# A change to a kernel

A Trainium2 kernel in raw Bass. Each change is traced through the code before it is run; then its result is given, and at the end why.

## The inputs

The reference program's inputs, by name, type and shape:

~~~text
x: float32 [12500, 16]
src: int32 [412500]
dst: int32 [412500]
edge_attr_8: float32 [412500, 8]
edge_weight: float32 [412500]
L0_gnn_W1: float32 [32, 16]
L0_gnn_b1: float32 [32]
L0_gnn_W2: float32 [16, 32]
L0_gnn_b2: float32 [16]
L1_gnn_node_enc_w0: float32 [16, 64]
L1_gnn_node_enc_b0: float32 [64]
L1_gnn_node_enc_w1: float32 [64, 64]
L1_gnn_node_enc_b1: float32 [64]
L1_gnn_node_enc_g: float32 [64]
L1_gnn_node_enc_beta: float32 [64]
L1_gnn_edge_enc_w0: float32 [8, 64]
L1_gnn_edge_enc_b0: float32 [64]
L1_gnn_edge_enc_w1: float32 [64, 64]
L1_gnn_edge_enc_b1: float32 [64]
L1_gnn_edge_enc_g: float32 [64]
L1_gnn_edge_enc_beta: float32 [64]
L1_gnn_edge_blk_w0: float32 [2, 192, 64]
L1_gnn_edge_blk_b0: float32 [2, 64]
L1_gnn_edge_blk_w1: float32 [2, 64, 64]
L1_gnn_edge_blk_b1: float32 [2, 64]
L1_gnn_edge_blk_g: float32 [2, 64]
L1_gnn_edge_blk_beta: float32 [2, 64]
L1_gnn_node_blk_w0: float32 [2, 128, 64]
L1_gnn_node_blk_b0: float32 [2, 64]
L1_gnn_node_blk_w1: float32 [2, 64, 64]
L1_gnn_node_blk_b1: float32 [2, 64]
L1_gnn_node_blk_g: float32 [2, 64]
L1_gnn_node_blk_beta: float32 [2, 64]
L1_gnn_dec_w0: float32 [64, 64]
L1_gnn_dec_b0: float32 [64]
L1_gnn_dec_w1: float32 [64, 16]
L1_gnn_dec_b1: float32 [16]
~~~

## The kernel

This version passes the check below. Parts that the changes do not touch are left out, as marked.

~~~python
import itertools
import concourse.bass as bass
from concourse import mybir
from contextlib import ExitStack
F32, I32, BF16, F16 = mybir.dt.float32, mybir.dt.int32, mybir.dt.bfloat16, mybir.dt.float16
ACT = mybir.ActivationFunctionType
ALU = mybir.AluOpType
AX = mybir.AxisListType
N = 12500
E = 412500
C = 98
NP = 128 * C
G = 8
NIT = 404
NT = NIT * G
NIST = 403
NB = 26
NTP = 128 * NB
NTL = NT - (NB - 1) * 128
TABW = 258
EPS = 1e-5
MAGIC = 1597463007.0
XP = 3
GL, GN = 14, 7
ROUND = 12582912.0
SLOT_TILE = [(s // 2) + 4 * (s % 2) for s in range(G)]
TILE_SLOT = [SLOT_TILE.index(t) for t in range(G)]
def in_block(nc, progs):
    with nc.Block() as block:
        for e, go in progs.items():
            {"tensor": block.tensor, "vector": block.vector, "scalar": block.scalar,
             "gpsimd": block.gpsimd, "sync": block.sync}[e](go)
class Mark:
    def __init__(self, sem):
        self.sem, self.base = sem, 0
    def __call__(self, n):
        return self.sem, self.base + n
    def passed(self, n):
        self.base += n
def bc(ap, shape):
    return ap.to_broadcast(shape)
def build(nc, a, out):
    ctx = ExitStack()
    with ctx:
        def sbuf(c, name, shape, dt=F32):
            return c.enter_context(nc.sbuf_tensor(name, shape, dt))
        def dram(name, shape, dt=F32):
            return nc.dram_tensor(name, shape, dt, kind="Internal").ap()
        def mark(name):
            return Mark(ctx.enter_context(nc.semaphore(name)))
# ... lines 51 to 69 left out
        pair = [ctx.enter_context(nc.psum_tensor(f"pair{i}", [128, 1024], F32)) for i in range(3)]
        ps = [pair[i // 2][:, 512 * (i % 2):512 * (i % 2) + 512] for i in range(6)]
        psw = ctx.enter_context(nc.psum_tensor("psw", [128, 1024], F32))
# ... lines 73 to 114 left out
        NA = sbuf(ctx, "NA", [128, C, 128])
# ... lines 116 to 118 left out
        def lasts_ahead(F):
            E = {80: 16, 64: 20, 16: 24}[F]
            return E, ahead[:, 0:E * F].rearrange("p (q f) -> p q f", f=F)
        def warm(eng):
            eng.activation(wrm[:, 1:2], wrm[:, 0:1], ACT.Silu)
        def newton(eng, y, v, t, m):
            eng.tensor_scalar(t.bitcast(I32), v.bitcast(I32), 1, None, ALU.arith_shift_right)
            eng.drain()
            eng.tensor_scalar(y.bitcast(I32), t.bitcast(I32), -1.0, MAGIC, ALU.mult, ALU.add)
            for _ in range(3):
                eng.drain()
                eng.tensor_tensor(t, y, y, ALU.mult)
                eng.drain()
                eng.scalar_tensor_tensor(out=m, in0=t, scalar=-0.5, in1=v, op0=ALU.mult, op1=ALU.mult)
                eng.drain()
                last = eng.scalar_tensor_tensor(out=y, in0=m, scalar=1.5, in1=y, op0=ALU.add, op1=ALU.mult)
            return last
        def per(ap, n):
            return bc(ap.rearrange("p (q o) -> p q o", o=1), [128, n, 128])
# ... lines 138 to 142 left out
        def tables():
            with ExitStack() as c:
# ... lines 145 to 185 left out
                HIT, CUM, BEST, ROW, TI, GI, ZERO, CN, ES, CHAIN, CAR, TAB, SOLO = range(1, 14)
                P_HIST, P_OFF, P_ROW, P_COL = range(1, 5)
                G_IOTA, G_TRI = 6, 7
# ... lines 189 to 221 left out
                def act(eng):
                    eng.dma_start(bn[:, :], a["base_n"].partition_broadcast(2)).then_inc(d_ends.sem, 16)
                    eng.dma_start(ln[:, :], a["last_n"].partition_broadcast(2)).then_inc(d_ends.sem, 16)
                    eng.dma_start(wnat, a["ew_t"].rearrange("(p q) e -> p q e", p=128)).then_inc(d_ew.sem, 16)
# ... lines 226 to 339 left out
        def weights():
            with ExitStack() as c:
# ... lines 342 to 344 left out
                DC = 7
# ... lines 346 to 364 left out
                SPLITS = [(e_b1[i], b1t[i], 64, 8) for i in range(3)] + [(n_b1[i], b1t[3 + i], 64, 8) for i in range(3)] + [
# ... lines 366 to 372 left out
                def colv(v):
                    return v.rearrange("(p o) -> p o", o=1)
                def rowv(v):
                    return v.rearrange("(o f) -> o f", o=1)
# ... lines 377 to 384 left out
                N_SP, N_ACT, N_ZERO = 6 * 3 + 2 * 8, 4 + 2 + 12 + 4 + 4 + 8 + 5 + 12 + 1, 8
# ... lines 386 to 457 left out
                def pool(eng):
                    eng.memset(blank[:, :], 0.0).then_inc(g_blank.sem, 1)
                    for n in range(C // DC):
                        k = n % 3
                        if n >= 3:
                            eng.wait_ge(*v_gd(n - 2))
                        for q in range(DC):
                            eng.indirect_dma_start(
                                out=gd[k][:, q, :], out_offset=None, in_=tab_d,
                                in_offset=bass.IndirectOffsetOnAxis(ap=tidx[:, n * DC + q:n * DC + q + 1], axis=0)).then_inc(d_gd[k].sem, 16)
                def pe(eng):
                    eng.wait_ge(*d_w(16 * N_SP))
                    eng.wait_ge(*d_wa(16 * N_ACT))
                    for s in range(2):
                        pb = ps[4 + s][0:1, 0:64]
                        eng.matmul(pb, bct[0][:, :], w0t[s][0:64, :], start=True, stop=False)
                        if s:
                            eng.matmul(pb, bct[1][:, :], w0t[s][0:64, :], start=False, stop=False)
                        eng.matmul(pb, ones[0:1, 0:1], b0t[s][:, :], start=False, stop=True).then_inc(p_bias.sem, 1)
# ... lines 477 to 495 left out
                def diagonal(eng, dst, half):
                    eng.memset(dst[:, :], 0.0)
                    eng.drain()
                    eng.tensor_copy(dst[0:64, 0:64], half[0:64, :])
                    eng.tensor_copy(dst[64:128, 64:128], half[64:128, :])
                def split(eng, n):
                    _, left, W, times = SPLITS[n]
                    for k in range(3):
                        eng.drain()
                        eng.tensor_copy(third[n][k][:, :].rearrange("o (s f) -> o s f", s=times),
                                        bc(left[:, :].rearrange("o (s f) -> o s f", s=1), [1, times, W])).then_inc(v_third.sem, 1)
                        if k < 2:
                            eng.drain()
                            eng.tensor_tensor(rest[n][k][:, :], left[:, :], third[n][k][:, 0:W], ALU.subtract)
                            left = rest[n][k]
                def row_of(eng, to, node):
                    eng.tensor_scalar(to[:, :], node, 1.0 / GL, -(GL - 1) / (2.0 * GL), ALU.mult, ALU.add)
                    eng.drain()
                    eng.tensor_scalar(to[:, :], to[:, :], ROUND, None, ALU.add)
                    eng.drain()
                    eng.tensor_scalar(to[:, :], to[:, :], -ROUND, None, ALU.add)
                    eng.drain()
# ... lines 518 to 574 left out
        def drive(eng, step, tail):
            for j in range(19):
                step(j, j // 8, j % 8)
            with eng.Fori(2, (NIST - 3) // 8) as i:
                for b in range(3, 11):
                    step(i * 8 + b, i, b)
            for j in range(NIST, NIST + tail):
                step(j, j // 8, j % 8)
        def turns(k, d):
            return (NIST - k + d - 1) // d
        def stage(j, off):
            return not isinstance(j, int) or 0 <= j - off < NIST
        def done(eng, sem, j, off):
            v = j - (off - 1)
            if not isinstance(v, int) or v > 0:
                eng.wait_ge(sem.sem, v + sem.base)
        def landed(eng, sems, n, i, b, off):
            d = len(sems)
            gen = i * (8 // d) + (b - off) // d
            if not isinstance(gen, int) or gen >= 0:
                m = sems[(b - off) % d]
                eng.wait_ge(m.sem, (gen + 1) * (16 * n) + m.base)
        def halves(eng, m, j, off, n):
            v = (j - off) * 2 + n
            if not isinstance(v, int) or v > 0:
                eng.wait_ge(m.sem, v + m.base)
        def settle(eng, sem):
            eng.sem_inc(sem, 1)
        iow8 = bc(iow[:, :].rearrange("p (o e) -> p o e", o=1), [128, G, 128])
        def onehot(eng, P, columns, j):
            return eng.tensor_tensor(P[:, :, :], bc(columns.rearrange("p (o e) -> p o e", o=1), [128, G, 128]),
                                     bc(dlT[:, bass.ds(j * G, G)].rearrange("p (s o) -> p s o", o=1), [128, G, 128]),
                                     ALU.is_equal)
        L_BW, L_Z, L_PT, L_PRE = 2, 2, 3, 4
        v_p, p_seg, a_seg, a_h, p_pre, p_x, a_sq, v_ln, v_msg = [
            mark(f"e_{n}") for n in ("vp", "pseg", "aseg", "ah", "ppre", "px", "asq", "vln", "vmsg")]
        v_pt, p_rt, a_rt, v_sum, a_zr = [mark(f"e_{n}") for n in ("vpt", "prt", "art", "vsum", "azr")]
        p_u, v_red, v_tab = [mark(f"e_{n}") for n in ("pu", "vred", "vtab")]
        s_m = [ctx.enter_context(nc.semaphore(f"e_mark{b}")) for b in range(2)]
# ... lines 614 to 616 left out
        def edge_loop(tag, FG, table, seg_d, mlp=None, attr=False, expand=False, zsrc=None, zw=None, zout=None, ew2=None, counted=None, held=None, xp=0):
            L_GA = 2 if expand else 3
            L_LN, L_SEG = (6, 8) if mlp else (5, 6)
            L_ST = L_SUM = L_SEG + 1
            AHEAD = 3 if expand else 8 - L_LN
            GA = G - xp
            near = held is not None
            FS = (64 if mlp else 0) + (FG if ew2 is not None else 0)
            FM = FS - FG if ew2 is not None else 64
            SP_ = 128 if FS == 80 else FS
            seg_rows = seg_d.rearrange("w t f -> w (t f)")
            with ExitStack() as c:
                def many(name, shape, dt=F32, n=2):
                    return [sbuf(c, f"{tag}_{name}{b}", shape, dt) for b in range(n)]
                def landings(name, n):
                    return [Mark(c.enter_context(nc.semaphore(f"{tag}_{name}{b}"))) for b in range(n)]
                columns = psw[:, 512:640] if expand else ps[4][:, 0:128]
                L_DONE = L_SUM + 1 if mlp and zout is not None and not attr else L_ST
                ix = many("ix", [128, G], I32, n=8)
                gt = many("gt", [128, G, FG], n=8)
                thin = near and not mlp
                P = many("P", [128, G, 128], BF16 if thin else F32)
                R = many("R", [128, G, FS])
                sg = many("sg", [128, G * FS])
                if mlp:
                    hT, sq = many("hT", [128, 512]), many("sq", [128, G, 64])
                    ss, vv, yy, tt, mq = [sbuf(c, f"{tag}_{n}", [128, G]) for n in ("ss", "vv", "yy", "tt", "mq")]
                    summed = zout is not None and not attr
                    DZ = 8 if summed else 4
                    s_zt = s_z[0:DZ]
                    zt = many("z", [16 if attr else 128, 512], n=DZ)
                if expand:
                    Pt, dl = many("Pt", [128, G * 128], BF16), many("dl", [128, 2 * G * 128], BF16)
                    Bw = many("Bw", [128, G, 192], BF16, n=4)
                    s_bw = landings("bw", 4)
                if held is not None:
                    Oh, dl = many("Oh", [128, GN, xp * 128], BF16), many("dl", [128, 2 * xp * 128], F16)
                    part = [sbuf(c, f"{tag}_part{k}", [128, GN, FG, GL], BF16) for k in range(3)]
# ... lines 655 to 657 left out
                    rest = sbuf(c, f"{tag}_rest", [128, G, FG])
                if zout is not None:
                    rT = many("rT", [128, 512], n=4)
                if attr:
                    zr = sbuf(c, f"{tag}_zr", [128, G, 64])
                def near_out(k, t):
                    return pair[k][:, 512 * (t // 2) + 224 * (t % 2):512 * (t // 2) + 224 * (t % 2) + 224]
                def windows(eng, which, j, b, first):
                    k = (b - L_BW) % 4
                    done(eng, p_pre, j, L_BW + 4)
                    settle(eng, s_m[0])
                    _, at = nc.values_load_multi_w_load_instructions(
                        basei[0:1, bass.ds((j - L_BW) * G + first, 4)], engines=[which], min_val=0, max_val=N * 192,
                        skip_runtime_bounds_check_because="a tile's first dst is a node's number")
                    for t in range(4):
                        eng.dma_start(Bw[k][:, first + t, :], tb_f[bass.ds(at[t], 128 * 192)].rearrange("(p f) -> p f", f=192)
                                      ).then_inc(s_bw[k].sem, 16)
                def load_z(eng, j, b):
                    k = (b - L_Z) % DZ
                    if summed:
                        done(eng, v_sum, j, L_Z + DZ)
                    else:
                        done(eng, p_pre, j, L_Z + DZ)
                    settle(eng, s_m[0])
                    src = a["attr_t"] if attr else zsrc
                    eng.dma_start(zt[k][:, :], src[bass.ds(j - L_Z, 1), :, :].rearrange("o p n -> p (o n)")).then_inc(s_z[k].sem, 16)
                def sp(eng):
                    if held is not None:
                        eng.dma_start(seg64_d[:, NT - 96:NT, :], bc(none_d.rearrange("w (o f) -> w o f", o=1), [128, 96, 64])
                                      ).then_inc(s_blank.sem, 16)
                    def step(j, i, b):
                        if stage(j, 0) and expand and b % 2 == 0:
                            h = (b // 2) % 2
                            done(eng, v_pt, j, 3)
                            settle(eng, s_m[0])
                            eng.dma_start(dl[h][:, :], dl_d[bass.ds(j * (G * 128), 2 * G * 128)].partition_broadcast(128)
                                          ).then_inc(s_dl[h].sem, 16)
                        if stage(j, 0) and held is not None and b % 2 == 0:
                            h = (b // 2) % 2
                            done(eng, v_pt, j, 3)
                            settle(eng, s_m[0])
                            eng.dma_start(dl[h][:, :].rearrange("p (o e) -> p o e", o=2),
                                          hp_d[bass.ds(j, 2), (XP - xp) * 128:].partition_broadcast(128)).then_inc(s_dl[h].sem, 16)
                        if stage(j, L_Z) and attr:
                            load_z(eng, j, b)
                        if stage(j, L_BW) and expand:
                            windows(eng, mybir.EngineType.SP, j, b, 0)
                    drive(eng, step, L_BW if expand or attr else 0)
                    if held is not None:
                        eng.wait_ge(*s_blank(16))
                def pool(eng):
                    def step(j, i, b):
                        if stage(j, L_GA):
                            k = (b - L_GA) % 8
                            done(eng, v_ix, j, L_GA)
                            if stage(j, L_GA + 1) and mlp:
                                landed(eng, s_g, GA, i, b, L_GA + 1)
                            settle(eng, s_m[1])
                            for s in range(GA):
                                eng.indirect_dma_start(out=gt[k][:, s, :], out_offset=None, in_=table[:, :],
                                                       in_offset=bass.IndirectOffsetOnAxis(ap=ix[k][:, s:s + 1], axis=0),
                                                       ).then_inc(s_g[k].sem, 16)
                    drive(eng, step, L_GA)
                    E, early = lasts_ahead(FS)
                    for k in range(2):
                        eng.wait_ge(*s_so[k](16 * (E * 128 // G // 2)))
                    for q in range(E):
                        eng.indirect_dma_start(
                            out=early[:, q, :], out_offset=None, in_=seg_d.rearrange("w t f -> (w t) f"),
                            in_offset=bass.IndirectOffsetOnAxis(ap=lidx[:, q:q + 1], axis=0)).then_inc(s_last[q // 4].sem, 16)
                def dve(eng):
                    eng.tensor_copy(columns, iow[:, :])
                    for k in range(AHEAD):
                        eng.tensor_copy(ix[k][:, :], srcT[:, k * G:k * G + G]).then_inc(v_ix.sem, 1)
                    eng.drain()
                    if counted == 0:
                        eng.tensor_tensor(NA[:, :, 64:128], bc(cnt[:, :].rearrange("p (c o) -> p c o", o=1), [128, C, 64]),
                                          bc(e_be[0][:, :].rearrange("p (o f) -> p o f", o=1), [128, C, 64]), ALU.mult)
                    elif counted is not None:
                        for k in range(C):
                            eng.scalar_tensor_tensor(out=NA[:, k, 64:128], in0=e_be[counted][:, :], scalar=cnt[:, k:k + 1],
                                                     in1=NA[:, k, 64:128], op0=ALU.mult, op1=ALU.add)
                    if held is not None:
                        table_parts(eng)
                    def chosen(j, k, k8):
                        done(eng, p_u, j, L_LN)
                        for t in range(xp):
                            last = eng.scalar_tensor_tensor(
                                out=own[:, t, :, :], in0=bc(iow[:, 0:GL].rearrange("p (f l) -> p f l", f=1), [128, FG, GL]),
                                scalar=colT[:, bass.ds((j - L_LN) * XP + XP - xp + t, 1)],
                                in1=near_out(k, t).rearrange("p (f l) -> p f l", l=GL), op0=ALU.is_equal, op1=ALU.mult)
                        last.then_inc(v_red.sem, 1)
                        eng.drain()
                        eng.reduce_sum(gt[k8][:, GA:G, :], own[:, :, :, :], axis=AX.X)
                        eng.drain()
                    def message_parts(eng, k):
                        eng.tensor_copy(Rp[k][:, :, 0, :], R[k][:, :, :])
                        eng.drain()
                        eng.tensor_tensor(rest[:, :, :], R[k][:, :, :], Rp[k][:, :, 0, :], ALU.subtract)
                        eng.drain()
                        eng.tensor_copy(Rp[k][:, :, 1, :], rest[:, :, :])
                        eng.drain()
                        return eng.tensor_tensor(Rp[k][:, :, 2, :], rest[:, :, :], Rp[k][:, :, 1, :], ALU.subtract)
                    def indices(j, b):
                        eng.tensor_copy(ix[(b + AHEAD) % 8][:, :], srcT[:, bass.ds((j + AHEAD) * G, G)]).then_inc(v_ix.sem, 1)
                    def step(j, i, b):
                        if expand and (stage(j, 0) or stage(j, L_PT)):
                            done(eng, p_pre, j, L_PT + 2)
                            if stage(j, 0):
                                indices(j, b)
                        if mlp and summed and stage(j, L_SUM):
                            k, kz = (b - L_SUM) % 4, (b - L_SUM) % DZ
                            done(eng, p_rt, j, L_SUM)
                            landed(eng, s_ro, 1, i, b, L_SUM + 4)
                            eng.scalar_tensor_tensor(out=rT[k][:, :], in0=ps[5][:, :], scalar=gct[1][:, 0:1], in1=zt[kz][:, :],
                                                     op0=ALU.mult, op1=ALU.add).then_inc(v_sum.sem, 1)
                        if stage(j, L_PT) and expand:
                            t = b - L_PT
                            h = (t // 2) % 2
                            eng.wait_ge(s_dl[h].sem, (i * 2 + t // 4 + 1) * 16 + s_dl[h].base)
                            eng.tensor_scalar(Pt[t % 2][:, :], dl[h][:, t % 2 * G * 128:(t % 2 + 1) * G * 128], iop[:, 0:1], None,
                                              ALU.is_equal).then_inc(v_pt.sem, 1)
                        if stage(j, L_PT) and held is not None:
                            t = b - L_PT
                            h = (t // 2) % 2
                            eng.wait_ge(s_dl[h].sem, (i * 2 + t // 4 + 1) * 16 + s_dl[h].base)
                            done(eng, p_u, j, L_PT + 2)
                            for g in range(GN):
                                last = eng.tensor_scalar(Oh[t % 2][:, g, :], dl[h][:, t % 2 * xp * 128:(t % 2 + 1) * xp * 128],
                                                         iog[:, g:g + 1], None, ALU.is_equal)
                            last.then_inc(v_pt.sem, 1)
                        if stage(j, L_LN):
                            k, k8 = (b - L_LN) % 2, (b - L_LN) % 8
                            if held is not None:
                                chosen(j, k, k8)
                            done(eng, p_seg, j, L_LN + 2)
                            if ew2 is not None:
                                landed(eng, s_g, GA, i, b, L_LN)
                                last = eng.tensor_tensor(R[k][:, :, FM:FS], gt[k8][:, :, :],
                                                         bc(ew2[:, bass.ds((j - L_LN) * G, G)].rearrange("p (s o) -> p s o", o=1),
                                                            [128, G, FG]), ALU.mult)
                                if thin:
                                    eng.drain()
                                    last = message_parts(eng, k)
                                last.then_inc(v_msg.sem, 1)
                        if stage(j, 0) and ew2 is not None:
                            indices(j, b)
                        if stage(j, L_LN):
                            k = (b - L_LN) % 2
                            onehot(eng, P[k], columns, j - L_LN).then_inc(v_p.sem, 1)
                            if mlp:
                                done(eng, a_sq, j, L_LN)
                                eng.reduce_sum(ss[:, :], sq[k][:, :, :], axis=AX.X)
                                eng.drain()
                                eng.tensor_scalar(vv[:, :], ss[:, :], 1.0 / 64, EPS, ALU.mult, ALU.add)
                                eng.drain()
                                newton(eng, yy[:, :], vv[:, :], tt[:, :], mq[:, :])
                                eng.drain()
                                if zout is not None:
                                    done(eng, p_rt, j, L_LN + 2)
                                eng.tensor_tensor(R[k][:, :, 0:64], ps[2 + k][:, :].rearrange("p (s f) -> p s f", s=G),
                                                  bc(yy[:, :].rearrange("p (s o) -> p s o", o=1), [128, G, 64]),
                                                  ALU.mult).then_inc(v_ln.sem, 1)
                    drive(eng, step, L_SUM if mlp and summed else L_LN)
                def table_parts(eng):
                    x = held.rearrange("p (g l) f -> p g f l", l=GL)
                    for n in range(3):
                        for g in range(GN):
                            eng.tensor_copy(part[n][:, g, :, :], x[:, g, :, :])
                        eng.drain()
                        if n < 2:
                            for g in range(GN):
                                eng.tensor_tensor(left[:, g, :, :], x[:, g, :, :], part[n][:, g, :, :], ALU.subtract)
                            eng.drain()
                            x = left[:, :, :, :]
                    eng.drain().then_inc(v_tab.sem, 1)
                def act(eng):
                    warm(eng)
                    def step(j, i, b):
                        if stage(j, L_SEG) and attr:
                            done(eng, v_ln, j, L_SEG)
                            done(eng, p_rt, j, L_SEG + 1)
                            eng.activation(zr[:, :, :], R[(b - L_SEG) % 2][:, :, 0:64], ACT.Copy).then_inc(a_zr.sem, 1)
                        if stage(j, L_LN) and mlp:
                            k = (b - L_LN) % 2
                            done(eng, p_x, j, L_LN)
                            done(eng, v_ln, j, L_LN + 2)
                            eng.activation(sq[k][:, :, :].rearrange("p s f -> p (s f)"), ps[2 + k][:, :],
                                           ACT.Square).then_inc(a_sq.sem, 1)
                        if stage(j, L_PRE) and mlp:
                            k = (b - L_PRE) % 2
                            done(eng, p_pre, j, L_PRE)
                            done(eng, p_x, j, L_PRE + 2)
                            if attr:
                                eng.activation(hT[k][:, :], ps[k][:, :], ACT.Silu, bias=e_b0[:, 0:1]).then_inc(a_h.sem, 1)
                            else:
                                eng.activation(hT[k][:, :], ps[k][:, :], ACT.Silu).then_inc(a_h.sem, 1)
                        if stage(j, L_SEG):
                            k = (b - L_SEG) % 2
                            done(eng, p_seg, j, L_SEG)
                            landed(eng, s_so, 1, i, b, L_SEG + 2)
                            eng.activation(sg[k][:, :].rearrange("p (t f) -> p t f", t=G),
                                           psw[:, 0:G * SP_].rearrange("p (t f) -> p t f", t=G)[:, :, 0:FS],
                                           ACT.Copy).then_inc(a_seg.sem, 1)
                            if attr:
                                done(eng, p_rt, j, L_SEG)
                                landed(eng, s_ro, 1, i, b, L_SEG + 4)
                                eng.activation(rT[(b - L_SEG) % 4][:, :], ps[5][:, :], ACT.Copy, scale=gct[0][:, 0:1]).then_inc(a_rt.sem, 1)
                        if stage(j, L_Z) and mlp and not attr:
                            load_z(eng, j, b)
                        if stage(j, L_BW) and expand:
                            windows(eng, mybir.EngineType.Activation, j, b, 4)
                        if stage(j, L_ST):
                            k = (b - L_ST) % 2
                            done(eng, a_seg, j, L_ST)
                            settle(eng, s_m[0])
                            eng.dma_start(seg_rows[:, bass.ds((j - L_ST) * (G * FS), G * FS)], sg[k][:, :]).then_inc(s_so[k].sem, 16)
                        if stage(j, L_DONE) and zout is not None:
                            k = (b - L_DONE) % 4
                            if summed:
                                done(eng, v_sum, j, L_DONE)
                            else:
                                done(eng, a_rt, j, L_DONE)
                            settle(eng, s_m[0])
                            eng.dma_start(zout[bass.ds(j - L_DONE, 1), :, :].rearrange("o p n -> p (o n)"), rT[k][:, :]
                                          ).then_inc(s_ro[k].sem, 16)
                    drive(eng, step, L_DONE)
                    for k in range(2):
                        eng.wait_ge(*s_so[k](16 * turns(k, 2)))
                    for k in range(4 if zout is not None else 0):
                        eng.wait_ge(*s_ro[k](16 * turns(k, 4)))
                def pe(eng):
                    if held is not None:
                        eng.wait_ge(*v_tab(1))
                    def fetch(j, b):
                        k = (b - L_PRE) % 2
                        done(eng, v_pt, j, L_PRE)
                        done(eng, v_red, j, L_PRE + 2)
                        for t in range(xp):
                            for g in range(GN):
                                for n in range(3):
                                    last = eng.matmul(near_out(k, t), Oh[k][:, g, 128 * t:128 * t + 128],
                                                      part[n][:, g, :, :].rearrange("p f l -> p (f l)"),
                                                      start=g == 0 and n == 0 and t % 2 == 0, stop=g == GN - 1 and n == 2,
                                                      skip_group_check=True)
                        last.then_inc(p_u.sem, 1)
                    def step(j, i, b):
                        if stage(j, L_PRE) and held is not None:
                            fetch(j, b)
                        if stage(j, L_LN) and mlp:
                            k = (b - L_LN) % 2
                            done(eng, a_h, j, L_LN)
                            done(eng, v_ln, j, L_LN + 2)
                            for q in range(4):
                                eng.matmul(ps[2 + k][:, 128 * q:128 * q + 128], hT[k][:, 128 * q:128 * q + 128],
                                           mlp[0][:, :], start=q == 0, stop=False, skip_group_check=True)
                            eng.matmul(ps[2 + k][:, :], ones67[32 * mlp[1]:32 * mlp[1] + 3, :], e_b1[mlp[1]], start=False, stop=True,
                                       skip_group_check=True).then_inc(p_x.sem, 1)
                        if stage(j, L_PRE) and mlp:
                            k = (b - L_PRE) % 2
                            done(eng, a_h, j, L_PRE + 2)
                            if expand:
                                landed(eng, s_g, G, i, b, L_PRE)
                                rows = gt[(b - L_PRE) % 8][:, :, :].rearrange("p s f -> p (s f)")
                                for q in range(4):
                                    eng.matmul(ps[k][:, 128 * q:128 * q + 128], rows[:, 128 * q:128 * q + 128],
                                               ident[:, :], start=q == 0, stop=False, is_transpose=True, skip_group_check=True)
                                landed(eng, s_bw, G, i, b, L_PRE)
                                done(eng, v_pt, j, L_PRE)
                                for q, n, h in itertools.product(range(4), range(3), range(2)):
                                    t = SLOT_TILE[2 * q + h]
                                    eng.matmul(ps[k][64 * h:64 * h + 64, 128 * q:128 * q + 128], Bw[(b - L_PRE) % 4][:, t, 64 * n:64 * n + 64],
                                               Pt[k][:, 128 * t:128 * t + 128], start=False, stop=False, skip_group_check=True)
                            landed(eng, s_zt, 1, i, b, L_PRE)
                            eng.matmul(ps[k][:, :], (e_w0 if attr else zw)[:, :], zt[(b - L_PRE) % DZ][:, :],
                                       start=not expand, stop=True, skip_group_check=True).then_inc(p_pre.sem, 1)
                        if stage(j, L_SEG):
                            k = (b - L_SEG) % 2
                            done(eng, v_p, j, L_SEG)
                            if mlp:
                                done(eng, v_ln, j, L_SEG)
                            if ew2 is not None:
                                done(eng, v_msg, j, L_SEG)
                            done(eng, a_seg, j, L_SEG + 1)
                            for s in range(G):
                                t = SLOT_TILE[s]
                                for n in range(3 if thin else 1):
                                    last = eng.matmul(psw[:, SP_ * t:SP_ * t + FS], P[k][:, s, :], Rp[k][:, s, n, :] if thin else R[k][:, s, :],
                                                      start=n == 0, stop=n == 2 or not thin)
                            last.then_inc(p_seg.sem, 1)
                            if zout is not None:
                                if summed:
                                    done(eng, v_sum, j, L_SEG + 1)
                                else:
                                    done(eng, a_rt, j, L_SEG + 1)
                                if attr:
                                    done(eng, a_zr, j, L_SEG)
                                flat = (zr if attr else R[k])[:, :, :].rearrange("p s f -> p (s f)")
                                for q in range(4):
                                    last = eng.matmul(ps[5][:, 128 * q:128 * q + 128], flat[:, 128 * q:128 * q + 128], ident[:, :],
                                                      start=q == 0, stop=q == 3, is_transpose=True, skip_group_check=True)
                                last.then_inc(p_rt.sem, 1)
                    drive(eng, step, L_SEG)
                progs = {"gpsimd": pool, "vector": dve, "scalar": act, "tensor": pe}
                if mlp or held is not None:
                    progs["sync"] = sp
                in_block(nc, progs)
                for m in (v_p, p_seg, a_seg):
                    m.passed(NIST)
                v_ix.passed(NIST + AHEAD)
                for m in (a_h, p_pre, p_x, a_sq, v_ln) if mlp else ():
                    m.passed(NIST)
                if expand or near:
                    v_pt.passed(NIST)
                for k in range(8):
                    s_g[k].passed(16 * GA * turns(k, 8))
                for k in range(DZ if mlp else 0):
                    s_z[k].passed(16 * turns(k, DZ))
                for k in range(2):
                    s_so[k].passed(16 * turns(k, 2))
                    if expand or near:
                        s_dl[k].passed(16 * ((NIT // 2 - k + 1) // 2))
                for k in range(4 if zout is not None else 0):
                    s_ro[k].passed(16 * turns(k, 4))
                if attr:
                    p_rt.passed(NIST)
                    a_rt.passed(NIST)
                if mlp and summed:
                    p_rt.passed(NIST)
                    v_sum.passed(NIST)
                if ew2 is not None:
                    v_msg.passed(NIST)
                if near:
                    v_tab.passed(1)
                    for m in (p_u, v_red):
                        m.passed(NIST)
        GROUPS = [(g, min(8, C - g)) for g in range(0, C, 8)]
        N_PART = 5
        LASTS = [(q, min(4, NB - q)) for q in range(0, NB, 4)]
        s_solo, s_first, s_part = [mark(f"s_{n}") for n in ("solo", "first", "part")]
        s_last = [mark(f"s_last{n}") for n in range(len(LASTS))]
        s_sum = [mark(f"s_sum{n}") for n in range(len(GROUPS))]
        p_lt, v_lt, v_scan, p_lb, v_lb = [mark(n) for n in ("p_lt", "v_lt", "v_scan", "p_lb", "v_lb")]
        class Sums:
            def __init__(self, c, tag, seg_d, FS, agg, room, runs, turned=None):
                self.FS, self.agg, self.seg_d = FS, agg, seg_d
                self.rows = seg_d.rearrange("w t f -> (w t) f")
                self.E, self.early = lasts_ahead(FS)
                self.late = sbuf(c, f"{tag}_late", [128, NB - self.E, FS])
                self.first = sbuf(c, f"{tag}_first", [128, NB, FS])
                self.LT = sbuf(c, f"{tag}_LT", [FS, NB * 128])[:, :] if turned is None else turned[0:FS, :]
                self.run = runs[0:FS, 0:NT]
                self.solo = room[0:FS, 0:NT]
            def tiles(self, q, n):
                return self.seg_d[0, q * 128:(q + n) * 128, :].rearrange("(q p) f -> p q f", p=128)
            def sp(self, eng):
                Q = NB - 1
                eng.dma_start(self.solo, solo_d.partition_broadcast(self.FS)).then_inc(s_solo.sem, 16)
                eng.dma_start(self.first[:, 0:Q, :], self.tiles(0, Q)).then_inc(s_first.sem, 16)
                eng.dma_start(self.first[0:NTL, Q, :], self.seg_d[0, Q * 128:NT, :]).then_inc(s_first.sem, 16)
                done = 0
                for n in range(1, len(LASTS), 2):
                    upto = min(LASTS[n][0] + LASTS[n][1], Q)
                    eng.wait_ge(*v_lb(n + 1))
                    eng.dma_start(self.tiles(done, upto - done), self.first[:, done:upto, :]).then_inc(s_part.sem, 16)
                    done = upto
                eng.wait_ge(*v_lb(len(LASTS)))
                eng.dma_start(self.tiles(done, Q - done), self.first[:, done:Q, :]).then_inc(s_part.sem, 16)
                eng.dma_start(self.seg_d[0, Q * 128:NT, :], self.first[0:NTL, Q, :]).then_inc(s_part.sem, 16)
            def last(self, q):
                return self.early[:, q, :] if q < self.E else self.late[:, q - self.E, :]
            def pool_last(self, eng):
                for q in range(self.E, NB):
                    eng.indirect_dma_start(
                        out=self.last(q), out_offset=None, in_=self.rows,
                        in_offset=bass.IndirectOffsetOnAxis(ap=lidx[:, q:q + 1], axis=0)).then_inc(s_last[q // 4].sem, 16)
            def pool_sums(self, eng):
                eng.wait_ge(*s_part(16 * N_PART))
                for n, (g, m) in enumerate(GROUPS):
                    for k in range(g, g + m):
                        eng.indirect_dma_start(
                            out=self.agg[:, k, :], out_offset=None, in_=self.rows,
                            in_offset=bass.IndirectOffsetOnAxis(ap=gidx[:, k:k + 1], axis=0)).then_inc(s_sum[n].sem, 16)
            def pe(self, eng):
                FS = self.FS
                for n, (g, m) in enumerate(LASTS):
                    eng.wait_ge(*s_last[n](16 * m))
                    need(eng, v_lt, n - 5)
                    for i in range(m):
                        last = eng.matmul(ps[n % 6][0:FS, 128 * i:128 * i + 128], self.last(g + i), ident[:, :],
                                          start=i == 0, stop=i == m - 1, is_transpose=True, skip_group_check=True)
                    last.then_inc(p_lt.sem, 1)
                eng.wait_ge(*v_scan(1))
                for n, (g, m) in enumerate(LASTS):
                    need(eng, v_lb, n - 5)
                    for i in range(m):
                        w = 128 if g + i < NB - 1 else NTL
                        last = eng.matmul(ps[n % 6][0:w, FS * i:FS * i + FS], self.run[:, (g + i) * 128:(g + i) * 128 + w],
                                          ident[0:FS, 0:FS], start=i == 0, stop=i == m - 1, is_transpose=True, skip_group_check=True)
                    last.then_inc(p_lb.sem, 1)
            def dve(self, eng):
                FS = self.FS
                eng.memset(self.run[:, 0:1], 0.0)
                for n, (g, m) in enumerate(LASTS):
                    eng.wait_ge(*p_lt(n + 1))
                    eng.tensor_copy(self.LT[:, g * 128:(g + m) * 128], ps[n % 6][0:FS, 0:128 * m]).then_inc(v_lt.sem, 1)
                eng.drain()
                eng.wait_ge(*s_solo(16))
                eng.tensor_tensor_scan(self.run[:, 1:NT], self.solo[:, 0:NT - 1], self.LT[:, 0:NT - 1], 0.0, ALU.mult, ALU.add
                                       ).then_inc(v_scan.sem, 1)
                eng.wait_ge(*s_first(32))
                for n, (g, m) in enumerate(LASTS):
                    eng.wait_ge(*p_lb(n + 1))
                    for i in range(m):
                        q = g + i
                        w = 128 if q < NB - 1 else NTL
                        last = eng.scalar_tensor_tensor(out=self.first[0:w, q, :], in0=ps[n % 6][0:w, FS * i:FS * i + FS],
                                                        scalar=goes[0:w, q:q + 1], in1=self.first[0:w, q, :], op0=ALU.mult, op1=ALU.add)
                    last.then_inc(v_lb.sem, 1)
            def passed(self):
                n = len(LASTS)
                for m, v in ((s_solo, 16), (s_first, 32), (s_part, 16 * N_PART), (v_scan, 1), (p_lt, n), (v_lt, n), (p_lb, n), (v_lb, n)):
                    m.passed(v)
                for m, (_, n) in zip(s_last, LASTS):
                    m.passed(16 * n)
                for m, (_, n) in zip(s_sum, GROUPS):
                    m.passed(16 * n)
        def landed_group(n):
            return s_sum[n](16 * GROUPS[n][1])
        def rounds(order, behind, go):
            for r in range(len(GROUPS) + max(behind)):
                for s in order:
                    if 0 <= r - behind[s] < len(GROUPS):
                        go(s, r - behind[s])
        def need(eng, m, n):
            if n > 0:
                eng.wait_ge(*m(n))
        def all16(ap):
            return ap[:, :, :].rearrange("p c f -> p (c f)")
        def b16(v):
            return bc(v[:, :].rearrange("p (c o) -> p c o", o=1), [128, C, 16])
        def norm16(eng, x, t1, st):
            eng.reduce_sum(st[0][:, :], x[:, :, :], axis=AX.X)
            eng.drain()
            eng.tensor_scalar(st[1][:, :], st[0][:, :], 1.0 / 16, None, ALU.mult)
            eng.drain()
            eng.tensor_tensor(x[:, :, :], x[:, :, :], b16(st[1]), ALU.subtract)
            eng.drain()
            eng.tensor_tensor(t1[:, :, :], x[:, :, :], x[:, :, :], ALU.mult)
            eng.drain()
            eng.reduce_sum(st[0][:, :], t1[:, :, :], axis=AX.X)
            eng.drain()
            eng.tensor_scalar(st[1][:, :], st[0][:, :], 1.0 / 16, EPS, ALU.mult, ALU.add)
            eng.drain()
            newton(eng, st[2][:, :], st[1][:, :], st[0][:, :], st[3][:, :])
            eng.drain()
            return eng.tensor_tensor(x[:, :, :], x[:, :, :], b16(st[2]), ALU.mult)
        edge_loop("g1", 16, xs_d, seg80_d, mlp=(e_w1[0], 0), attr=True, zout=z_d, ew2=ew, counted=0)
        def conv1():
            with ExitStack() as c:
                room = sbuf(c, "c1_room", [128, NT])
                agg = sbuf(c, "agg80", [128, C, 80])
                tx = ys
                sums = Sums(c, "ns80", seg80_d, 80, agg, room, all16(agg), all16(agg)[:, NB * 128:2 * NB * 128])
                xT = [room[0:64, 256 * k:256 * k + 256] for k in range(2)]
                hT = [room[:, 512 + 256 * k:768 + 256 * k] for k in range(2)]
                v_tx, p_xt, a_xt, p_hid, a_hid, p_y, v_y, s_ys = [
                    mark(n) for n in ("c_vtx", "c_pxt", "c_axt", "c_phid", "c_ahid", "c_py", "c_vy", "c_sys")]
                ORDER, BEHIND = (2, 3, 0, 1), (0, 0, 1, 1)
                def quarters(m):
                    return [(h, min(4, m - 4 * h)) for h in range((m + 3) // 4)]
                def sp(eng):
                    sums.sp(eng)
                    eng.wait_ge(*v_y(len(GROUPS)))
                    eng.dma_start(ys_d.rearrange("(p c) f -> p (c f)", p=128), all16(ys)).then_inc(s_ys.sem, 16)
                    eng.wait_ge(*s_ys(16))
                def pool(eng):
                    sums.pool_last(eng)
                    sums.pool_sums(eng)
                def pe(eng):
                    sums.pe(eng)
                    def go(s, n):
                        k, (g, m) = n % 2, GROUPS[n]
# ... lines 1141 to 1165 left out
                    def go(s, n):
                        k, (g, m) = n % 2, GROUPS[n]
                        w, W = min(4, m), 128 * len(quarters(m))
                        if s == 1:
                            eng.wait_ge(*p_xt(n + 1))
                            need(eng, p_hid, n - 1)
                            eng.activation(xT[k][0:16 * w, 0:W], ps[k][0:16 * w, 0:W], ACT.Copy).then_inc(a_xt.sem, 1)
                        if s == 2:
                            eng.wait_ge(*p_hid(n + 1))
                            need(eng, p_y, n - 1)
                            eng.activation(hT[k][0:32 * w, 0:W], ps[2 + k][0:32 * w, 0:W], ACT.Relu,
                                           bias=g_b1[0:32 * w, 0:1]).then_inc(a_hid.sem, 1)
# ... lines 1178 to 1200 left out
        conv1()
        edge_loop("g2", 16, ys_d, seg16_d, ew2=ew, held=ys[:, :, :], xp=XP)
        n_in, n_t, n_x, n_h, n_hid, n_mlp, n_sq, n_ss, n_rr, n_new, n_nt, n_nT, n_u, n_out, n_dec, n_fin, n_end, n_tb = [
            mark(f"n_{n}") for n in ("in", "t", "x", "h", "hid", "mlp", "sq", "ss", "rr", "new", "nt", "nT", "u", "out", "dec", "fin", "end", "tb")]
        n_ab = [mark(f"n_ab{k}") for k in range(2)]
        def node_phase(tag, seg_d, w0, b0, stage_i, edges=None, nxt=None):
            with ExitStack() as c:
                enc, dec = edges is None, nxt is None
                FS = 16 if enc else 64
                def two(name, shape):
                    return [sbuf(c, f"{tag}_{name}{b}", shape) for b in range(2)]
# ... lines 1212 to 1216 left out
                AB = two("AB", [128, 8, 128]) if not dec else None
                TB = [sbuf(c, f"{tag}_TB{b}", [128, 8, 192], BF16) for b in range(2)] if not dec else None
# ... lines 1219 to 1227 left out
                ORDER, BEHIND = (6, 2, 3, 4, 7, 5, 0, 1, 8), (0, 0, 1, 1, 2, 2, 3, 3, 3)
# ... lines 1229 to 1248 left out
                def pool(eng):
                    sums.pool_last(eng)
                    sums.pool_sums(eng)
                def pe(eng):
                    sums.pe(eng)
                    def go(s, n):
                        k, (g, m) = n % 2, GROUPS[n]
                        W = 64 * m
# ... lines 1257 to 1270 left out
                        if s == 2:
                            eng.wait_ge(*n_x(n + 1))
                            need(eng, n_hid, n)
                            if enc:
                                for i in range(m // 2):
                                    K = min(64, 16 * m)
# ... lines 1277 to 1320 left out
                def act(eng):
                    warm(eng)
                    def go(s, n):
                        k, (g, m) = n % 2, GROUPS[n]
                        W = 64 * m
# ... lines 1326 to 1358 left out
                def dve(eng):
# ... lines 1360 to 1372 left out
                        def wide(v):
                            return bc(v.rearrange("p (c o) -> p c o", o=1), [128, m, 16])
# ... lines 1375 to 1396 left out
                    def go(s, n):
                        k, (g, m) = n % 2, GROUPS[n]
                        if s == 0 and enc:
                            if n % 2 == 0:
                                convolved(n)
                        elif s == 0:
                            av, sv = agg[:, g:g + m, :], NA[:, g:g + m, 64:128]
                            eng.wait_ge(*landed_group(n))
# ... lines 1405 to 1459 left out
        cg.close()
        edge_loop("s0", 64, ta_d, seg64_d, mlp=(e_w1[1], 1), expand=True, zsrc=z_d, zw=zw[0], zout=e_d, counted=1)
        node_phase("n0", seg64_d, nb_w0[0], n_b0[1], 1, edges=1, nxt=1)
        edge_loop("s1", 64, ta_d, seg64_d, mlp=(e_w1[2], 2), expand=True, zsrc=e_d, zw=zw[1], counted=2)
        node_phase("n1", seg64_d, nb_w0[1], n_b0[2], 2, edges=2)
def kernel(**inputs):
# ... lines 1466 to 1471 left out
    def padded(x, fill):
        return _np.concatenate([x, _np.full((pad,) + x.shape[1:], fill, x.dtype)])
    def slots(x):
        x = x.reshape(NIT, 2, 4, 128).transpose(3, 0, 2, 1)
        return _np.ascontiguousarray(x.reshape(128, NT))
# ... lines 1477 to 1500 left out
    for n, x in arr.items():
        x = _np.ascontiguousarray(x)
        arrays[f"in_{n}"] = x
        args[n] = nc.dram_tensor(f"in_{n}", x.shape, _mybir.dt.from_np(x.dtype), kind="ExternalInput").ap()
    out = nc.dram_tensor("out_0", (N, 16), _mybir.dt.float32, kind="ExternalOutput").ap()
# ... lines 1506 to 1509 left out
~~~

## The check

Each version is built for the chip and then run in the instruction-level simulator with its race detector on. The run must end, and the outputs must be finite and agree with the reference within bounds. A version can fail by a data race, a semaphore race, a deadlock, NaN or inf, wrong values, a read of memory that it has not written, or a refusal by the build. The simulator fills memory that was never written with NaN and refuses most reads of bytes that still belong to an earlier tile. The race detector takes semaphore waits and drains, with what follows from them, as order. Queue order serves between TensorE's matmuls and transposes, except in the row-tile case below; on another engine it does not order a compute instruction's write after an earlier compute instruction's read, whatever the distance. It also counts as data races, when nothing orders them, two engines on one PSUM bank and 32-partition quadrant, reads included; two matmuls from different row tiles of one tiling mode into one bank and quadrant; and two Pool instructions in which different Q7 cores both read or both write the same 16 partitions, the cores being counted from each operand's start partition. A wait on an engine's compute instruction covers its earlier compute instructions. Most reads of SBUF or PSUM bytes last written under another tensor's name are refused, padding included.

## Change 1, to the kernel above

~~~diff
--- before.py
+++ after.py
@@ -915,7 +915,8 @@
                                        skip_group_check=True).then_inc(p_x.sem, 1)
                         if stage(j, L_PRE) and mlp:
                             k = (b - L_PRE) % 2
-                            done(eng, a_h, j, L_PRE + 2)
+                            if not stage(j, L_LN):
+                                done(eng, a_h, j, L_PRE + 2)
                             if expand:
                                 landed(eng, s_g, G, i, b, L_PRE)
                                 rows = gt[(b - L_PRE) % 8][:, :, :].rearrange("p s f -> p (s f)")
@@ -933,10 +934,8 @@
                                        start=not expand, stop=True, skip_group_check=True).then_inc(p_pre.sem, 1)
                         if stage(j, L_SEG):
                             k = (b - L_SEG) % 2
-                            done(eng, v_p, j, L_SEG)
-                            if mlp:
-                                done(eng, v_ln, j, L_SEG)
-                            if ew2 is not None:
+                            if not mlp:
+                                done(eng, v_p, j, L_SEG)
                                 done(eng, v_msg, j, L_SEG)
                             done(eng, a_seg, j, L_SEG + 1)
                             for s in range(G):
~~~

### Trace

1. Hunk 1, `pe` of `edge_loop`, stage L_PRE: `done(eng, a_h, j, L_PRE + 2)` now runs only if `not stage(j, L_LN)`; it guards `ps[k]` against the Silu's read and touches semaphore a_h. Hunk 2, stage L_SEG: for mlp loops the waits on v_p, v_ln and v_msg go; for the loop without mlp, v_p and v_msg stay. They guard P[k] and R[k], which the matmuls into `psw` read.

2. Constants: with mlp, `L_LN, L_SEG = (6, 8)`, L_PRE = 4, NIST = 403. `done(sem, j, off)` waits for j - (off - 1), and only if that is positive. `drive` runs j = 0..18, then the register loop with i = 2..49 and j = i*8 + b for b = 3..10 (19..402), then the tail j = 403..402+tail. For `pe`, tail = L_SEG = 8, so the tail is 403..410.

3. Hunk 1: is a Silu read of `ps[k]` left unguarded? The removed wait has off 6, so value j - 5. The L_LN branch above issues `done(eng, a_h, j, L_LN)`, also j - 5, in the same step. For j = 4 and 5 the value is not positive, so nothing was ever waited. For j = 6 both are a_h >= 1; at j = 100, 95; the last L_PRE trip is j = 406, a_h >= 401, with L_LN still active (400 < 403). In the register loop `stage` is always true. The dropped wait repeats the one above it everywhere.

4. Hunk 2 without mlp (g2): `ew2=ew` is passed, so the old code waited on v_p and v_msg, and the new branch issues both with the same offsets. Nothing changes there.

5. Hunk 2 with mlp, first trip j = 8: the old wait is v_ln >= 1. The L_LN branch of the same step has `done(eng, v_ln, j, L_LN + 2)`, off 8, so v_ln >= 1 as well. On the vector engine the order of iteration 0 is message and v_msg, then `onehot(...)` and v_p, then the R write and v_ln. The check says a wait on an engine's compute instruction covers its earlier compute instructions, so v_ln >= 1 covers P[0] and both parts of R[0].

6. Middle trip j = 100: the L_LN branch waits v_ln >= 93, and the segment matmuls read iteration 92, whose v_ln increment is number 93. This is sufficient. The register loop behaves identically.

7. Tail: is the L_LN branch active whenever L_SEG is? `stage(j, 6)` needs j - 6 < 403, so j <= 408. `stage(j, 8)` needs j <= 410. At j = 408 the wait v_ln >= 401 matches iteration 400. At j = 409 the L_LN branch is skipped, and the matmuls read iteration 401 in P[1] and R[1], which needs v_ln >= 402. At j = 410 iteration 402 in P[0] and R[0] needs v_ln >= 403.

8. Does another wait supply the order at j = 409? Stage L_PRE is over too (405 >= 403). Before the matmuls stands `done(eng, a_seg, j, L_SEG + 1)`, a_seg >= 401. That is iteration 400's copy in scalar step 408. Before it, scalar has waited at most `done(eng, v_ln, j, L_SEG)` = 401 and, in L_LN, `done(eng, v_ln, j, L_LN + 2)` = 401. No v_ln 402 follows from it. p_x and a_sq of iteration 402 depend on v_ln only to 401. PE's own last wait in step 408, a_h >= 403, also comes from Silu copies gated by p_pre and p_x, not by v_ln 402.

9. In g1 a wait on a_zr (value 402) would imply v_ln 402, since `zr` is copied after `done(eng, v_ln, j, L_SEG)`. It is issued after the `psw` matmuls have been queued, so it orders only the transposes. At j = 410 a_seg >= 402 comes from scalar step 409, which waited v_ln >= 402; iteration 402 needs 403, so the gap persists.

10. The writer on the other side is vector step 407: `eng.tensor_tensor(R[k][:, :, 0:64], ...)` of iteration 401, preceded by a Newton chain with many drains. Its only signal is v_ln 402. The write and the PE read of R[1][:, :, 0:64] are on different engines with no path between them. In the other direction, vector writes after the old reads through `done(eng, p_seg, j, L_LN + 2)`, which does not help the new read.

11. Waits were only removed, and every increment stays, so no cycle appears and `passed` counts still match. Stale values may follow, but they depend on timing.

12. Weighing: hunk 1 is sound; hunk 2 is sound through j = 408 and loses the order for the last two iterations of each mlp loop, first in g1 at j = 409. A detector working from waits should report vector's write of R[1] against PE's read. The forecast is a data race.

Verdict before the run: it fails with a data race (chance of passing: 4 in 100).

### Result

The version failed with a data race.

~~~text
RaceCondition: Single-core race (core 0)
READ(g1_R1) without proper synchronization with prior op WRITE(g1_R1) which is DVE instruction #7108, but this READ is only synchronized with DVE instructions through #7107.
Prior Instruction I-2957 : DVE TensorTensor wait:S[e_g1]>=6528 out=[dt.float32@g1_R1_set+64:[[640, 128], [80, 8], [1, 16]]] in=[dt.float32@g1_gt1_set:[[128, 128], [1, 128]], dt.float32@ew_set+3208:[[3232, 128], [1, 8], [0, 16]]] op=AluOpType.mult  update:S[e_vmsg]++1
Current Instruction I-4375 :  PE Matmult wait:S[e_aseg]>=401 out=[dt.float32@psw_set:[[1024, 128], [1, 80]]] in=[dt.float32@g1_R1_set:[[640, 128], [1, 80]], dt.float32@g1_P1_set:[[1024, 128], [1, 128]]] start_tensor_calc=True stop_tensor_calc=True tile_size=(128, 128) tile_position=(0, 0) 
~~~

## Trying a fix

Step 8 found this: at j = 409 only S[e_aseg]>=401 precedes the PE read of g1_R1. Wait 6528 = 16 * 8 * 51 marks DVE #7108 as iteration 401's message multiply, the first R[1] write, ahead of the Newton chain's write in step 10.

~~~diff
--- before.py
+++ after.py
@@ -935,4 +935,6 @@
                         if stage(j, L_SEG):
                             k = (b - L_SEG) % 2
+                            if mlp and not stage(j, L_LN):
+                                done(eng, v_ln, j, L_SEG)
                             if not mlp:
                                 done(eng, v_p, j, L_SEG)
~~~

At j = 409 and 410 the tensor engine now waits for v_ln >= 402 and 403, each the last vector write of the iteration read, so the message half of R and P are covered too. Until j = 408 the L_LN wait has the same value. Both counts are reached, since vector finishes iteration 402 in step 408 without needing these matmuls; its p_seg wait is 401. The condition serves g1, s0 and s1 alike. The remaining risk is a hidden fault in hunk 1. Chance of passing: 95 in 100.

The patched version passed the check.

The run confirms that `done(eng, v_ln, j, L_SEG)` restores the order, though the version was not run on a chip. The patch cures the race, keeps all of hunk 1 and leaves out the mlp loops' `v_p`, `v_ln` and `v_msg` waits of stage L_SEG through j = 408. At j = 409 and 410 it puts back the wait on `v_ln` alone; those on `v_p` and `v_msg` stay out, since `v_ln` covers them. The restored wait runs in g1, s0 and s1 alike, but only g1 and s1 need it: in s0 waits on v_sum already order those reads. Neither hunk was tested alone.

## Why change 1 failed

The rule that decides the case is that engines are ordered only by the waits they make. It comes from the check, and the Trainium skill's architecture page says likewise that engines run in parallel and meet only through semaphores. Before the change, PE's own L_SEG waits on `v_p`, `v_ln` and, with `ew2`, `v_msg` protected these reads on every trip, the drain trips included. A chip could read stale R or P (not run).

The trace in hindsight. The forecast was right, by the real cause. Steps 7 and 8 decided it. Step 8 is false in "PE's own last wait in step 408, a_h >= 403": after it come v_ln >= 401, a_seg >= 400, a_rt >= 400 and, last in g1, a_zr >= 401; none reaches v_ln 402, so its conclusion stands for g1. Step 10 followed the later write of R[1][:, :, 0:64]; the message names elements 64 to 79, equally uncovered. The result settles that no indirect path orders j = 409 in g1. The gap at j = 410 in g1 and those in s1 were not reported separately. Step 12 is false in "the last two iterations of each mlp loop": s0 is `summed`, and after its `psw` matmuls PE waits `done(eng, v_sum, j, L_SEG + 1)`. At j = 408 that is v_sum >= 400, which vector raises in its step 408, after v_ln 402; at j = 409 it is v_sum >= 401, raised after v_ln 403. So s0 keeps the order at j = 409 and 410. Hunk 1, judged sound in step 3, is kept by the patched version, which passed. No step rested on left-out lines.

To carry over. When a wait in a software-pipelined loop is removed because another stage's branch issues the same count, check the drain trips, where the earlier stage is already inactive while the later one still reads, and look in each loop for any other wait that orders those reads, as `v_sum` does in s0.
